# Vector engine stage schedule of the fast graph-attention layer: placement of the adjacency-bit combines and of the last row tile's ELU and residual update

A Trainium2 kernel in raw Bass, reviewed for correctness before it was run.

## The reference

~~~python
import numpy as np
import jax
import jax.numpy as jnp
def _softmax(x, axis=-1):
    return jax.nn.softmax(x, axis=axis)
def _gelu(x):
    return jax.nn.gelu(x, approximate=True)
def _silu(x):
    return jax.nn.silu(x)
def _sigmoid(x):
    return jax.nn.sigmoid(x)
def _layernorm(x, axis=-1, eps=1e-05):
    m = jnp.mean(x, axis=axis, keepdims=True)
    v = jnp.var(x, axis=axis, keepdims=True)
    return (x - m) / jnp.sqrt(v + eps)
def _scatter_add(tgt, idx, src, axis=0):
    return tgt.at[idx].add(src)
def _segment_sum(src, seg, n):
    return jax.ops.segment_sum(src, seg, n)
kernel_name = 'mk_adj_preln_d2_adj_r2_4a2ce2'
def setup_inputs(seed: int=0):
    np.random.seed(seed)
    _w = jnp.asarray
    def _rec_inputs():
        import jax
        import jax.numpy as jnp
        _gk = jax.random.key(seed)
        x = -0.0005207 + 1.001 * jax.random.normal(jax.random.fold_in(_gk, 1), (4096, 128), jnp.float32)
        _w = (1.0 + jnp.arange(4096, dtype=jnp.float32)) ** (-0.5)
        _w = _w / _w.mean()
        _pij = jnp.clip(0.000488281 * _w[:, None] * _w[None, :], 0.0, 1.0)
        _a = jax.random.uniform(jax.random.fold_in(_gk, 2), (4096, 4096)) < _pij
        adj = _a.astype(jnp.int32)
        return (x, adj)
    x, adj = _rec_inputs()
    def _L0_gnn_setup():
        import jax, jax.numpy as jnp
        import numpy as np
        ALPHA = 0.2
        MASK_VAL = -9000000000000000.0
        key = jax.random.key(seed)
        k1, k2, k3, k4 = jax.random.split(key, 4)
        N, Fin, Fout = (4096, 128, 128)
        h = jax.random.normal(k1, (N, Fin), dtype=jnp.float32)
        adj = jax.random.randint(k2, (N, N), 0, 2, dtype=jnp.int32)
        W = jax.random.normal(k3, (Fin, Fout), dtype=jnp.float32) * 0.06
        a = jax.random.normal(k4, (2 * Fout, 1), dtype=jnp.float32) * 0.06
        return {'h': h, 'adj': adj, 'W': W, 'a': a}
    _L0_gnn_all = _L0_gnn_setup()
    _L0_gnn_in = {k: v for k, v in _L0_gnn_all.items() if k in ('W', 'a')}
    del _L0_gnn_all
    def _L1_gnn_setup():
        import jax, jax.numpy as jnp
        import numpy as np
        ALPHA = 0.2
        NEG_FILL = -9000000000000000.0
        key = jax.random.key(seed)
        k_h, k_adj, k_W, k_a = jax.random.split(key, 4)
        N, D_IN, D_OUT = (4096, 128, 128)
        h = jax.random.normal(k_h, (N, D_IN), dtype=jnp.float32)
        adj = jax.random.randint(k_adj, (N, N), 0, 2, dtype=jnp.int32)
        W = jax.random.normal(k_W, (D_IN, D_OUT), dtype=jnp.float32) * (1.414 * np.sqrt(2.0 / (D_IN + D_OUT)))
        a = jax.random.normal(k_a, (2 * D_OUT, 1), dtype=jnp.float32) * (1.414 * np.sqrt(2.0 / (2 * D_OUT + 1)))
        return {'h': h, 'adj': adj, 'W': W, 'a': a}
    _L1_gnn_all = _L1_gnn_setup()
    _L1_gnn_in = {k: v for k, v in _L1_gnn_all.items() if k in ('W', 'a')}
    del _L1_gnn_all
    return {'x': x, 'adj': adj, 'L0_gnn_W': _L0_gnn_in['W'], 'L0_gnn_a': _L0_gnn_in['a'], 'L1_gnn_W': _L1_gnn_in['W'], 'L1_gnn_a': _L1_gnn_in['a']}
def reference(x, adj, L0_gnn_W, L0_gnn_a, L1_gnn_W, L1_gnn_a):
    import jax
    import jax.numpy as jnp
    def _L0_gnn_ref(h, adj, W, a):
        import jax, jax.numpy as jnp
        import numpy as np
        ALPHA = 0.2
        MASK_VAL = -9000000000000000.0
        Fout = W.shape[1]
        Wh = h @ W
        a1, a2 = (a[:Fout, 0], a[Fout:, 0])
        e = (Wh @ a1)[:, None] + (Wh @ a2)[None, :]
        e = jnp.where(e > 0, e, ALPHA * e)
        e = jnp.where(adj > 0, e, MASK_VAL)
        attention = jax.nn.softmax(e, axis=1)
        h_prime = attention @ Wh
        return jax.nn.elu(h_prime)
    def _L1_gnn_ref(h, adj, W, a):
        import jax, jax.numpy as jnp
        import numpy as np
        ALPHA = 0.2
        NEG_FILL = -9000000000000000.0
        d_out = W.shape[1]
        Wh = h @ W
        Wh1 = Wh @ a[:d_out]
        Wh2 = Wh @ a[d_out:]
        e = Wh1 + Wh2.T
        e = jnp.where(e > 0, e, ALPHA * e)
        scores = jnp.where(adj > 0, e, NEG_FILL)
        attention = jax.nn.softmax(scores, axis=1)
        h_prime = attention @ Wh
        return jax.nn.elu(h_prime)
    h = jnp.maximum(_layernorm(x, axis=-1), 0.0)
    x = x + _L0_gnn_ref(h, adj, L0_gnn_W, L0_gnn_a)
    h = jnp.maximum(_layernorm(x, axis=-1), 0.0)
    x = x + _L1_gnn_ref(h, adj, L1_gnn_W, L1_gnn_a)
    return x
_drawn_inputs = setup_inputs
def setup_inputs(seed=0):
    import zlib
    import numpy as np
    out = dict(_drawn_inputs(seed))
    spreads = {}
    factors = {}
    for name, (base, spread) in spreads.items():
        noise = np.random.default_rng([zlib.crc32(name.encode()), seed]).standard_normal(out[name].shape)
        drawn = base * np.exp(spread * noise) if base else spread * noise
        out[name] = jnp.asarray(drawn.astype(out[name].dtype))
    for name, factor in factors.items():
        out[name] = (out[name] * factor).astype(out[name].dtype)
    return out
~~~

## The kernel before

This version passed the check below.

Parts that the change does not touch are left out, as marked.

~~~python
from contextlib import ExitStack
import concourse.bass as bass
from concourse import mybir
P = 128
ALPHA = 0.2
MASKED = 9.0e15
EPS = 1e-5
BYTES = 4
GROUP = BYTES * P
BITS = (0x08, 0x10, 0x20, 0x40)
BIT_VALUE = (2.0 ** -6, 2.0 ** -5, 2.0 ** -3, 2.0)
ALL_BITS = 0x78787878
BLOCK_TILES = 4
BLOCK = BLOCK_TILES * P
LOW_SCALE = 2048.0
T_MAX = 6.0
V_BOUND = 10.0
DEN_UNIT = 16.0
TINY = 1e-30
HUGE = 1e30
ALU = mybir.AluOpType
ACT = mybir.ActivationFunctionType
AX = mybir.AxisListType
# ... lines 24 to 32 left out
class Ticks:
    def __init__(self, eng, semaphore, step):
        self.eng, self.semaphore, self.step = eng, semaphore, step
        self.value = eng.alloc_register()
        eng.reg_mov(self.value, step)
    def wait(self, value):
        if isinstance(value, int):
            return self.eng.wait_ge(self.semaphore, value)
        self.eng.wait_ge(self.semaphore, self.value)
        self.eng.reg_add(self.value, self.value, self.step)
def fast_layer(nc, layer, x_in, adj, w_in, a_in, out, mem):
    first = layer == 0
    n = adj.shape[0]
    tiles = n // P
    blocks = n // BLOCK
    groups = n // GROUP
    words = n // BYTES // P
    assert blocks == groups == words == 8
    HALF = n // 2
    W = 2 * (P + 1)
# ... lines 53 to 56 left out
    with ExitStack() as ctx:
        def sem(name):
            return ctx.enter_context(nc.semaphore(f"layer{layer}_{name}"))
# ... lines 60 to 77 left out
        tmp = take(tiles)
        h_sum = take(blocks)
        col = take(12)
        n2, root, c_v, k_v, h_total = (col[:, k:k + 1] for k in range(5))
# ... lines 82 to 100 left out
        PAIR = 2 * (P + 1) + 2
# ... lines 102 to 108 left out
        X_PARTS = 4
# ... lines 110 to 147 left out
        POOL, SCALAR = 0, 1
        POOL_TILE = 2
        ACT_TILES = (0, 1, 3)
        dve_bytes = ((0, 1), (0,)) if first else ((0,), (0,))
        act_bytes = [[byte for byte in range(BYTES) if byte not in mine] for mine in dve_bytes]
        def compared(by, b, g):
            whole, odd = g // 2, g % 2
            per_pair = len(by[0]) + len(by[1])
            return b * (groups // 2 * per_pair) + (whole * per_pair + len(by[0]) + odd * len(by[1]))
        def act_tile(b, k):
            return b * 3 + (ACT_TILES.index(k % BLOCK_TILES) + 3 * (k // BLOCK_TILES))
        def prologue_steps(eng, step):
            with eng.Fori(0, blocks // 2 - 2) as i:
                for r in range(2):
                    step(i * 2 + r, i, r)
            for c in range(blocks - 4, blocks):
                step(c, c // 2, c % 2)
        def stages(eng, stage):
            stage(-1, 1, first, first, True, False)
            stage(0, 0, first, first, True, True)
            with eng.Fori(0, blocks // 2 - 2) as i:
                stage(i * 2 + 1, 1, first, first, True, True)
                stage(i * 2 + 2, 0, first, first, True, True)
            stage(blocks - 3, 1, first, False, True, True)
            stage(blocks - 2, 0, False, False, True, True)
            stage(blocks - 1, 1, False, False, False, True)
        with nc.Block() as block:
            @block.sync
            def _(sp):
                sp.dma_start(w_sb, w_in).then_inc(loaded, 16)
                sp.dma_start(a_rep, a_in.rearrange("c o -> o c").broadcast_to([P, 2 * P])).then_inc(loaded, 16)
                if first:
# ... lines 180 to 193 left out
                    for who, tile in ((SCALAR, 0), (POOL, POOL_TILE)):
                        for h in range(2):
                            load(who, tile, h)
                    with sp.Fori(0, blocks - 1) as b:
                        load_for_act(b * 4 + 1, act_tile(b, 1))
                        load_for_pool(b * 4 + (4 + POOL_TILE), b + 1, 0)
                        load_for_act(b * 4 + 3, act_tile(b, 3))
                        load_for_pool(b * 4 + (4 + POOL_TILE), b + 1, 1)
                        load_for_act(b * 4 + 4, act_tile(b, 4))
                    load_for_act(tiles - 3, act_tile(blocks - 1, 1))
                    load_for_act(tiles - 1, act_tile(blocks - 1, 3))
                else:
                    with sp.Fori(0, blocks) as b:
                        sp.wait_ge(x_done, b * BLOCK_TILES + BLOCK_TILES)
                        sp.dma_start(out[bass.ds(b * BLOCK, BLOCK), :].rearrange("(t p) f -> p t f", p=P),
                                     x_sb[:, bass.ds(b * BLOCK_TILES, BLOCK_TILES), :]).then_inc(stored, 16)
                    sp.wait_ge(stored, 16 * blocks)
            @block.gpsimd
            def _(pool):
                if first:
                    arrived = [Ticks(pool, adj_in[POOL][h], 16) for h in range(2)]
                    with pool.Fori(0, blocks) as m:
                        pool.wait_ge(transposed, m * 4 + (POOL_TILE - 4 + 3))
                        for h in range(2):
# ... lines 218 to 222 left out
            def _(pe):
# ... lines 224 to 228 left out
                def transpose_h(c, r):
                    pe.wait_ge(norm_ready, c + 1)
                    for k in range(BLOCK_TILES):
                        last = nc.tensor.transpose(pro[:, 0, k * P:(k + 1) * P], norm[r][:, k * P:(k + 1) * P], ident[:, :])
                    last.then_inc(h_psum, 1)
# ... lines 234 to 239 left out
                def project(c, i, r):
                    if first and not isinstance(c, int):
                        if r == 0:
                            transpose_adj(i, SCALAR, i * 2 + 2)
                    elif first and c == blocks - 4:
                        transpose_adj(POOL_TILE, POOL, 2)
                    elif first and c == blocks - 3:
                        transpose_adj(3, SCALAR, 6)
                    pe.wait_ge(hT_ready, c + 1)
                    pe.wait_ge(v_ready, c + 1)
                    for b in range(BYTES):
                        o = (b % 2) * (P + 1)
                        nc.tensor.matmul(acc[:, r, b // 2, o:o + P + 1], hT[r][:, b::BYTES], wx, start=True, stop=True)
                    for k in range(BLOCK_TILES):
                        last = nc.tensor.matmul(acc[:, r, k // 2, W + k % 2:W + k % 2 + 1], hT[r][:, k * P:(k + 1) * P],
                                                wa[:, 0:1], start=True, stop=True)
                    last.then_inc(projected, 1)
                    if not (isinstance(c, int) and c == blocks - 1):
                        transpose_h(c + 1, 1 - r)
                    pe.wait_ge(s_kept, c + 1)
# ... lines 260 to 266 left out
                pe.reg_mov(masks_built.value, groups + 1)
                pe.reg_mov(sums_read.value, BLOCK_TILES + 1)
                pe.wait_ge(ready, 1)
                def multiply(b, r, k, group_range):
                    if 0 in group_range:
                        sums_read.wait(b * BLOCK_TILES + (k + 1))
                    for g in group_range:
                        if k == 0:
# ... lines 275 to 282 left out
                    if groups - 1 in group_range:
                        last.then_inc(acc_done, 1)
                def stage(b, r, transposing, ahead, building, multiplying):
                    for k in range(BLOCK_TILES):
                        if transposing:
                            tile = b * BLOCK_TILES + (2 * BLOCK_TILES + k)
                            if k == POOL_TILE:
                                transpose_adj(tile, POOL, b * 2 + 6)
                            else:
                                transpose_adj(tile, SCALAR, b * 6 + 2 * (act_tile(2, k) + 1))
                        if not multiplying:
                            multiply(0, 0, 0, range(max(2 * k - 1, 0), 2 * k + 1 if k < BLOCK_TILES - 1 else groups))
                        elif isinstance(b, int) and b == 0 and k == 0:
                            pass
                        else:
                            multiply(b, r, k, range(groups))
                stages(pe, stage)
            @block.scalar
            def _(act):
# ... lines 302 to 307 left out
                nc.scalar.activation(std, var, ACT.Sqrt).then_inc(std_ready, 1)
                if not first:
                    weight_norm()
                act.sem_inc(s_kept, 1)
# ... lines 312 to 325 left out
                def copy_out(c, i, r):
# ... lines 327 to 332 left out
                    for k, slope in enumerate((1.0, ALPHA)):
                        nc.scalar.activation(exps[r][:, k, :], t_low[r], ACT.Exp, scale=slope).then_inc(exp_t, 1)
                    if not (isinstance(c, int) and c == blocks - 1):
                        relu(c + 1, 1 - r)
                    if first:
                        if not isinstance(c, int):
                            pack(i + 1, i, (r,))
                        elif c >= blocks - 2:
                            pack(3, 3, (r,))
                    for k in range(2):
# ... lines 343 to 354 left out
                act.wait_ge(ready, 1)
                def stage(b, r, transposing, ahead, building, multiplying):
                    def compare(g):
                        if not building or g >= groups:
                            return
                        below_t = masks[1 - r][1][:, g, :].bitcast(I8).rearrange("p (i b) -> p b i", b=BYTES)
# ... lines 361 to 364 left out
                    def pack_tile(k, halves=(0, 1)):
                        tile = b * BLOCK_TILES + (2 * BLOCK_TILES + k)
                        pack(b * 3 + act_tile(2, k), tile - (2 if k == 3 else 1), halves)
                    compare(0)
                    if transposing:
                        pack_tile(1, (1,) if multiplying else (0, 1))
                    compare(1)
                    compare(2)
                    for k in range(BLOCK_TILES):
                        tile = b * BLOCK_TILES + k
                        if multiplying:
                            act.wait_ge(den_steps, tile * 6 + 3)
                            nc.scalar.activation(fill, mean_rep, ACT.Copy, scale=flag).then_inc(fill_ready, 1)
                        if ahead and k == 2:
                            pack_tile(BLOCK_TILES)
                        if ahead and k == 3:
                            pack_tile(BLOCK_TILES + 1, (0,))
                        compare(2 * k + 3)
                        compare(2 * k + 4)
                        if transposing and k < 2:
                            pack_tile(3, (k,))
                        if multiplying:
                            act.wait_ge(h_ready, tile + 3)
                            nc.scalar.activation(e_buf, h_buf, ACT.Relu, scale=-1.0).then_inc(e_neg, 1)
                            act.wait_ge(e_neg, tile + 1)
                            nc.scalar.activation(e_buf, e_buf, ACT.Exp, scale=-1.0).then_inc(e_ready, 1)
                        if building or multiplying:
                            act.wait_ge(ready, 1)
                stages(act, stage)
            @block.vector
            def _(dve):
# ... lines 396 to 417 left out
                def layer_norm():
                    for t in range(tiles):
                        if first and t % (tiles // X_PARTS) == 0:
                            dve.wait_ge(x_loaded[t * X_PARTS // tiles], 16)
                        last = nc.vector.bn_stats(stats[:, t, :], x_sb[:, t, :])
# ... lines 423 to 442 left out
                    nc.vector.tensor_scalar(tmp, tmp, -0.5, 1.5, ALU.mult, ALU.add).then_inc(ln, 1)
                    dve.wait_ge(ln, 12)
                    nc.vector.tensor_tensor(rstd, rstd, tmp, ALU.mult).then_inc(ln, 1)
                    dve.wait_ge(ln, 13)
                for step in (weights, layer_norm) if first else (layer_norm, weights):
                    step()
                def normalise(c, r):
                    for k in range(BLOCK_TILES):
                        t = c * BLOCK_TILES + k
                        last = nc.vector.tensor_scalar(norm[r][:, k * P:(k + 1) * P],
                                                       x_sb[:, bass.ds(t, 1), :].rearrange("p t f -> p (t f)"),
                                                       mean[:, bass.ds(t, 1)], rstd[:, bass.ds(t, 1)],
                                                       ALU.subtract, ALU.mult)
                    last.then_inc(norm_ready, 1)
                def combine(tile, step):
                    where = bits[:, :, bass.ds(tile * P, P)]
                    came = tr[:, step::4, :].bitcast(U32)
                    if step == 0:
                        dve.wait_ge(transposed, tile + 3)
                        nc.vector.tensor_scalar(where, came, word(BITS[0]), ALL_BITS, ALU.bitwise_and, ALU.bitwise_xor)\
                            .then_inc(combined, 1)
                    else:
                        dve.wait_ge(combined, tile * 4 + (step + 1))
                        nc.vector.scalar_tensor_tensor(where, came, word(BITS[step]), where, ALU.bitwise_and,
                                                       ALU.bitwise_xor).then_inc(combined, 1)
                def split(c, i, r):
                    j = c * BYTES
                    t_of = v_sb[r][:, :, P:2 * (P + 1):P + 1]
                    dve.wait_ge(v_ready, c + 3)
                    nc.vector.tensor_scalar(t_low[r].rearrange("p (a b) -> p a b", a=2), t_of, T_MAX, -T_MAX,
                                            ALU.min, ALU.max).then_inc(bounded, 1)
                    nc.vector.tensor_copy(s_col[:, bass.ds(c * BLOCK_TILES, BLOCK_TILES)].rearrange("p (a b) -> p a b", a=2),
                                          v_sb[r][:, :, W:W + 2])
                    nc.vector.tensor_copy(t_all[:, bass.ds(j, BYTES)].rearrange("p (a b) -> p a b", a=2), t_of)
                    if not (isinstance(c, int) and c >= blocks - 2):
                        normalise(c + 2, r)
                    dve.wait_ge(exp_t, c * 2 + 2)
                    nc.vector.tensor_tensor(exps[r], exps[r], gains[:, bass.ds(j, BYTES)].unsqueeze(1)
                                            .broadcast_to([P, 2, BYTES]), ALU.mult).then_inc(gained, 1)
                    dve.wait_ge(gained, c + 1)
                    nc.vector.tensor_scalar(scaled[r][:, :, :, P], exps[r], DEN_UNIT, None, ALU.mult)
                    v_of = v_sb[r][:, :, 0:2 * (P + 1)].rearrange("p a (b f) -> p a b f", b=2)[:, :, :, 0:P]
                    for k in range(2):
                        nc.vector.tensor_tensor(scaled[r][:, k, :, 0:P].rearrange("p (a b) f -> p a b f", a=2), v_of,
                                                exps[r][:, k, :].rearrange("p (a b) -> p a b", a=2).unsqueeze(3)
                                                .broadcast_to([P, 2, 2, P]), ALU.mult).then_inc(v_scaled, 1)
                    tile = i if not isinstance(c, int) else c - (blocks - 4) + POOL_TILE
                    if first and (r == 0 if not isinstance(c, int) else c < blocks - 2):
                        for step in range(4):
                            combine(tile, step)
                    for k in range(2):
                        dve.wait_ge(hi_ready, c * 2 + (k + 1))
                        nc.vector.scalar_tensor_tensor(parts[:, bass.ds(j, BYTES), k, P + 1:W],
                                                       parts[:, bass.ds(j, BYTES), k, 0:P + 1], -LOW_SCALE,
                                                       scaled[r][:, k, :, :], ALU.mult, ALU.add).then_inc(parts_ready, 1)
                if first:
                    dve.sem_inc(combined, 1)
                for c in range(2):
                    normalise(c, c)
                prologue_steps(dve, split)
                dve.wait_ge(hT_ready, blocks)
                nc.vector.reduce_sum(h_total, h_sum, AX.X).then_inc(head, 1)
                dve.wait_ge(head, 1)
                nc.vector.tensor_scalar(h_rep, h_total.broadcast_to([P, P]), 1.0 / n, None, ALU.mult).then_inc(head, 1)
                dve.wait_ge(parts_ready, 2 * blocks)
                nc.vector.tensor_scalar(neg_t, t_all, -1.0, None, ALU.mult)
                nc.vector.tensor_scalar(s_neg, s_col, 1.0 - ALPHA, 0.0, ALU.mult, ALU.min).then_inc(head, 1)
                nc.vector.tensor_scalar(tmp, s_col, ALPHA - 1.0, 0.0, ALU.mult, ALU.min).then_inc(head, 1)
                nc.vector.scalar_tensor_tensor(mean, t_all, -1.0, t_all, ALU.mult, ALU.max).then_inc(head, 1)
                dve.wait_ge(head, 5)
                nc.vector.tensor_scalar(mean, mean, T_MAX, None, ALU.is_le).then_inc(head, 1)
                dve.wait_ge(head, 6)
                nc.vector.tensor_reduce(mem["bad"][:, 2 * layer + 1:2 * layer + 2], mean, axis=AX.X, op=ALU.min)\
                    .then_inc(head, 1)
                dve.wait_ge(mean_psum, 1)
                nc.vector.tensor_copy(mean_rep, pro[:, 0, 0:P])
                dve.wait_ge(row_exp, 2)
                nc.vector.tensor_scalar(w4[:, :, 1], w4[:, :, 0], 1.0 / LOW_SCALE, None, ALU.mult).then_inc(head, 1)
                nc.vector.tensor_scalar(w4[:, :, 3], w4[:, :, 2], 1.0 / LOW_SCALE, None, ALU.mult).then_inc(head, 1)
                dve.wait_ge(head, 9)
                nc.vector.tensor_scalar(w4k, w4, k_v, None, ALU.mult).then_inc(ready, 1)
                dve.sem_inc(h_ready, 2)
                def stage(b, r, transposing, ahead, building, multiplying):
                    nxt = b * groups + groups
                    rows = bass.ds(b * BLOCK + BLOCK, BLOCK)
                    def compare(g):
                        below_t = masks[1 - r][1][:, g, :].bitcast(U8).rearrange("p (i b) -> p b i", b=BYTES)
                        for byte in dve_bytes[g % 2]:
                            j = BYTES * g + byte
                            nc.vector.tensor_scalar(below_t[:, byte, :], s_rows[:, rows], neg_t[:, j:j + 1],
                                                    float(BITS[g % 4]), ALU.is_lt, ALU.mult).then_inc(below, 1)
                    def cut_neg(g):
                        neg = masks[1 - r][1][:, g, :]
                        dve.wait_ge(below, compared(dve_bytes, b + 1, g))
                        dve.wait_ge(signed, compared(act_bytes, b + 1, g))
                        nc.vector.scalar_tensor_tensor(neg, neg, word(BITS[g % 4]), bits[:, g // 4, rows],
                                                       ALU.bitwise_and, ALU.bitwise_and).then_inc(neg_ready, 1)
                    def cut_pos(g):
                        dve.wait_ge(neg_ready, nxt + (g + 1))
                        nc.vector.scalar_tensor_tensor(masks[1 - r][0][:, g, :], bits[:, g // 4, rows],
                                                       word(BITS[g % 4]), masks[1 - r][1][:, g, :],
                                                       ALU.bitwise_and, ALU.bitwise_xor).then_inc(masks_ready, 1)
                    def row(k):
                        return b * BLOCK_TILES + k
                    def weigh_sums(k):
                        dve.wait_ge(acc_done, row(k) + 1)
                        w_t = w4[:, bass.ds(row(k), 1), :].rearrange("p t (a b) -> p (t a) b", a=2)
                        nc.vector.tensor_tensor(den4.rearrange("p (a b) -> p a b", a=2), acc[:, k % 2, :, P:W:P + 1], w_t,
                                                ALU.mult).then_inc(den_steps, 1)
                    def add_sums(k):
                        dve.wait_ge(den_steps, row(k) * 6 + 1)
                        nc.vector.reduce_sum(den, den4, AX.X).then_inc(den_steps, 1)
                    def guard(k):
                        dve.wait_ge(den_steps, row(k) * 6 + 2)
                        nc.vector.tensor_scalar(flag, den, 0.0, None, ALU.is_equal).then_inc(den_steps, 1)
                        nc.vector.tensor_scalar(den, den, TINY, None, ALU.max).then_inc(den_steps, 1)
                    def invert(k):
                        dve.wait_ge(den_steps, row(k) * 6 + 4)
                        nc.vector.reciprocal(rec, den).then_inc(den_steps, 1)
                    def row_factors(k):
                        wk_t = w4k[:, bass.ds(row(k), 1), :].rearrange("p t k -> p (t k)")
                        dve.wait_ge(den_steps, row(k) * 6 + 5)
                        nc.vector.tensor_scalar(w4r, wk_t, rec, None, ALU.mult).then_inc(den_steps, 1)
                    def average(k, m):
                        o = (m % 2) * (P + 1)
                        if m == 0:
                            dve.wait_ge(den_steps, row(k) * 6 + 6)
                            dve.wait_ge(fill_ready, row(k) + 1)
                        else:
                            dve.wait_ge(h_steps, row(k) * 3 + m)
                        nc.vector.scalar_tensor_tensor(h_buf, acc[:, k % 2, m // 2, o:o + P], w4r[:, m:m + 1],
                                                       h_buf if m else fill, ALU.mult, ALU.add)\
                            .then_inc(h_steps if m < 3 else h_ready, 1)
                    def elu(k):
                        dve.wait_ge(e_ready, row(k) + 1)
                        nc.vector.scalar_tensor_tensor(e_buf, e_buf, -1.0, h_buf, ALU.add, ALU.max).then_inc(up_ready, 1)
                    def update(k):
                        x_t = x_sb[:, bass.ds(row(k), 1), :].rearrange("p t f -> p (t f)")
                        dve.wait_ge(up_ready, row(k) + 1)
                        nc.vector.tensor_tensor(x_t, x_t, e_buf, ALU.add).then_inc(x_done, 1)
                    def build(g, *steps):
                        if building and g < groups:
                            for step in steps:
                                step(g)
                    def combine_tile(k, step):
                        if transposing and k < BLOCK_TILES:
                            combine(b * BLOCK_TILES + (2 * BLOCK_TILES + k), step)
                    combine_tile(0, 0)
                    build(0, compare)
                    combine_tile(0, 1)
                    build(0, cut_neg)
                    combine_tile(0, 2)
                    build(0, cut_pos)
                    combine_tile(0, 3)
                    for k in range(BLOCK_TILES):
                        g = 2 * k + 1
                        if multiplying:
                            weigh_sums(k)
                        build(g, compare)
                        if multiplying:
                            add_sums(k)
                            if k:
                                elu(k - 1)
                            guard(k)
                            if k:
                                update(k - 1)
                            invert(k)
                        build(g, cut_neg)
                        if multiplying:
                            row_factors(k)
                        combine_tile(k + 1, 0)
                        for m in range(4):
                            if multiplying:
                                average(k, m)
                            if m < 3:
                                combine_tile(k + 1, m + 1)
                        build(g, cut_pos)
                        build(g + 1, compare, cut_neg, cut_pos)
                    if multiplying:
                        elu(BLOCK_TILES - 1)
                        update(BLOCK_TILES - 1)
                stages(dve, stage)
def general_layer(nc, layer, x_in, adj, w_in, a_in, out, x_sb, ident, room, psum):
    n = adj.shape[0]
    tiles = n // P
    with ExitStack() as ctx:
        def sem(name):
            return ctx.enter_context(nc.semaphore(f"general{layer}_{name}"))
        at = [0, 0]
        def take(words, part=1):
            at[part] += words
            return room[part][:, at[part] - words:at[part]]
        adj_tile = take(n, 0).bitcast(I32)
        score = take(n, 0)
        prob = take(n, 0)
        t_rows = take(n, 0)
        v_all = take(n, 0).rearrange("p (t f) -> p t f", f=P)
        probT = take(n, 0).rearrange("p (t i) -> p t i", i=P)
        w_ext = take(P + 2)
        a_rep = take(2 * P)
        products = take(2 * P)
        wa2_rep = take(P)
        s_all = take(tiles)
        norm_tile = take(P)
        hT = take(P)
        norm = score.rearrange("p (t f) -> p t f", f=P)
        squares = prob.rearrange("p (t f) -> p t f", f=P)
        out_tile = take(P)
        pos = take(P)
        neg = take(P)
        mean = take(tiles)
        var = take(tiles)
        std = take(tiles)
        rstd = take(tiles)
        tmp = take(tiles)
        row_max = take(1)
        neg_max = take(1)
        row_sum = take(1)
        recip = take(1)
        _, psH, psV, psT, psP, psO = psum[0], psum[1], psum[2], psum[3], psum[4:6], psum[6]
        loaded = sem("loaded")
        wa_steps = sem("wa_steps")
        ln = sem("ln")
        norm_ready = sem("norm_ready")
        std_ready = sem("std_ready")
        h_transposed = sem("h_transposed")
        hT_ready = sem("hT_ready")
        projected = sem("projected")
        kept = sem("kept")
        adj_loaded = sem("adj_loaded")
        sc = sem("sc")
        exp_done = sem("exp_done")
        p_transposed = sem("p_transposed")
        probT_ready = sem("probT_ready")
        product = sem("product")
        ep = sem("ep")
        elu_exp = sem("elu_exp")
        stored = sem("stored")
        SC_STEPS, EP_STEPS = 8, 6
        groups = tiles // 4
        with nc.Block() as block:
            @block.gpsimd
            def _(pool):
                if layer == 0:
                    pool.dma_start(x_sb[:, :, :], x_in.rearrange("(t p) f -> p t f", p=P)).then_inc(loaded, 16)
                pool.dma_start(w_ext[:, 0:P], w_in).then_inc(loaded, 16)
                pool.dma_start(a_rep, a_in.rearrange("c o -> o c").broadcast_to([P, 2 * P])).then_inc(loaded, 16)
            @block.sync
            def _(sp):
                with sp.Fori(0, tiles) as i:
                    sp.wait_ge(sc, i * SC_STEPS + 1)
                    sp.dma_start(adj_tile, adj[bass.ts(i, P), :]).then_inc(adj_loaded, 16)
                if layer == 1:
                    sp.wait_ge(ep, tiles * EP_STEPS + 1)
                    sp.dma_start(out.rearrange("(t p) f -> p t f", p=P), x_sb[:, :, :]).then_inc(stored, 16)
                    sp.wait_ge(stored, 16)
            @block.tensor
            def _(pe):
                pe.wait_ge(loaded, 48 if layer == 0 else 32)
                pe.wait_ge(wa_steps, 4)
                with pe.Fori(0, tiles) as i:
                    pe.wait_ge(norm_ready, i + 1)
                    nc.tensor.transpose(psH[:, 0:P], norm_tile, ident[:, :]).then_inc(h_transposed, 1)
                    pe.wait_ge(hT_ready, i + 1)
                    nc.tensor.matmul(psV[:, 0:P + 2], hT, w_ext, start=True, stop=True)
                    nc.tensor.matmul(psT[:, 0:P], wa2_rep, hT, start=True, stop=True).then_inc(projected, 1)
                pe.sem_inc(product, 1)
                with pe.Fori(0, tiles) as i:
                    pe.wait_ge(exp_done, i + 1)
                    for g in range(groups):
                        if g < 2:
                            pe.wait_ge(probT_ready, i * groups + 1)
                        else:
                            pe.wait_ge(probT_ready, i * groups + g)
                        for k in range(4):
                            j = 4 * g + k
                            last = nc.tensor.transpose(psP[g % 2][:, k * P:(k + 1) * P],
                                                       prob[:, j * P:(j + 1) * P], ident[:, :])
                        last.then_inc(p_transposed, 1)
                    pe.wait_ge(probT_ready, i * groups + (groups + 1))
                    pe.wait_ge(ep, i * EP_STEPS + 1)
                    for j in range(tiles):
                        last = nc.tensor.matmul(psO[:, 0:P], probT[:, j, :], v_all[:, j, :],
                                                start=(j == 0), stop=(j == tiles - 1))
                    last.then_inc(product, 1)
            @block.scalar
            def _(act):
                act.wait_ge(ln, 6)
                nc.scalar.activation(std, var, ACT.Sqrt).then_inc(std_ready, 1)
                with act.Fori(0, tiles) as i:
                    act.wait_ge(h_transposed, i + 1)
                    nc.scalar.activation(hT, psH[:, 0:P], ACT.Relu).then_inc(hT_ready, 1)
                act.sem_inc(probT_ready, 1)
                with act.Fori(0, tiles) as i:
                    act.wait_ge(sc, i * SC_STEPS + (SC_STEPS + 1))
                    nc.scalar.activation(prob, score, ACT.Exp, bias=neg_max, accum_out=row_sum).then_inc(exp_done, 1)
                    act.wait_ge(product, i + 1)
                    for g in range(groups):
                        act.wait_ge(p_transposed, i * groups + (g + 1))
                        nc.scalar.activation(probT[:, 4 * g:4 * g + 4, :], psP[g % 2][:, 0:4 * P].rearrange("p (t i) -> p t i", i=P),
                                             ACT.Copy).then_inc(probT_ready, 1)
                    act.wait_ge(ep, i * EP_STEPS + 4)
                    nc.scalar.activation(neg, neg, ACT.Exp).then_inc(elu_exp, 1)
            @block.vector
            def _(dve):
                def run(count, base, signal, ops):
                    for k, op in enumerate(ops):
                        op().then_inc(signal, 1)
                        dve.wait_ge(signal, base + (count + k + 1))
                dve.wait_ge(loaded, 48 if layer == 0 else 32)
                for c in range(2):
                    nc.vector.tensor_tensor(products[:, c * P:(c + 1) * P], w_ext[:, 0:P], a_rep[:, c * P:(c + 1) * P],
                                            ALU.mult).then_inc(wa_steps, 1)
                dve.wait_ge(wa_steps, 2)
                nc.vector.reduce_sum(w_ext[:, P:P + 2], products.rearrange("p (c f) -> p c f", c=2), AX.X).then_inc(wa_steps, 1)
                dve.wait_ge(wa_steps, 3)
                nc.vector.tensor_copy(wa2_rep, w_ext[:, P + 1:P + 2].broadcast_to([P, P])).then_inc(wa_steps, 1)
                per_row = lambda v: v.unsqueeze(2).broadcast_to([P, tiles, P])
                run(0, 0, ln, [
                    lambda: nc.vector.reduce_sum(mean, x_sb[:, :, :], AX.X),
                    lambda: nc.vector.tensor_scalar(mean, mean, 1.0 / P, None, ALU.mult),
                    lambda: nc.vector.tensor_tensor(norm, x_sb[:, :, :], per_row(mean), ALU.subtract),
                    lambda: nc.vector.tensor_tensor(squares, norm, norm, ALU.mult),
                    lambda: nc.vector.reduce_sum(var, squares, AX.X),
# ... lines 767 to 811 left out
def build(nc, x, adj, w0, a0, w1, a1, out):
    n = adj.shape[0]
    tiles = n // P
    with ExitStack() as ctx:
        def sb(name, shape, dtype):
            return ctx.enter_context(nc.sbuf_tensor(name, shape, dtype))
        def sem(name):
            return ctx.enter_context(nc.semaphore(name))
# ... lines 820 to 839 left out
        psum = ctx.enter_context(nc.psum_tensor("psum", [P, 8, 512], F32))
# ... lines 841 to 876 left out
INPUTS = ["x", "adj", "L0_gnn_W", "L0_gnn_a", "L1_gnn_W", "L1_gnn_a"]
def kernel(**inputs):
# ... lines 879 to 883 left out
    for name in INPUTS:
        arrays[f"in_{name}"] = np.ascontiguousarray(inputs[name])
        a = arrays[f"in_{name}"]
        args.append(nc.dram_tensor(f"in_{name}", a.shape, mybir.dt.from_np(a.dtype), kind="ExternalInput").ap())
    shape = inputs["x"].shape
    args.append(nc.dram_tensor("out_x", shape, F32, kind="ExternalOutput").ap())
# ... lines 890 to 893 left out
~~~

## The change

The change reorders the Vector engine's work inside each block stage. The four combine steps for a stage's first adjacency tile move into the k = 3 slot of the stage before, interleaved with the averages, under the existing `ahead` flag; only the opening stage still combines its own first tile up front. The ELU and residual update of a block's last row tile move into the next stage, between the first group's mask steps, so the engine has independent work while the Scalar engine computes the exponential. The last block keeps its ELU and update at the end.

~~~diff
--- before.py
+++ after.py
@@ -584,17 +584,21 @@
                         if building and g < groups:
                             for step in steps:
                                 step(g)
                     def combine_tile(k, step):
-                        if transposing and k < BLOCK_TILES:
+                        if transposing if k < BLOCK_TILES else ahead:
                             combine(b * BLOCK_TILES + (2 * BLOCK_TILES + k), step)
-                    combine_tile(0, 0)
+                    before = multiplying and not (isinstance(b, int) and b == 0)
+                    if not multiplying:
+                        for step in range(4):
+                            combine_tile(0, step)
                     build(0, compare)
-                    combine_tile(0, 1)
+                    if before:
+                        elu(-1)
                     build(0, cut_neg)
-                    combine_tile(0, 2)
+                    if before:
+                        update(-1)
                     build(0, cut_pos)
-                    combine_tile(0, 3)
                     for k in range(BLOCK_TILES):
                         g = 2 * k + 1
                         if multiplying:
                             weigh_sums(k)
@@ -617,9 +621,9 @@
                             if m < 3:
                                 combine_tile(k + 1, m + 1)
                         build(g, cut_pos)
                         build(g + 1, compare, cut_neg, cut_pos)
-                    if multiplying:
+                    if isinstance(b, int) and b == blocks - 1:
                         elu(BLOCK_TILES - 1)
                         update(BLOCK_TILES - 1)
                 stages(dve, stage)
 def general_layer(nc, layer, x_in, adj, w_in, a_in, out, x_sb, ident, room, psum):
~~~

## The check

The check is the build for the chip, then a run in the instruction-level simulator with its race detector on. The run must end, and the outputs must be finite and agree with the reference within bounds. The ways it can end:

A. it passes
B. a data race: two accesses to the same memory (SBUF, PSUM or DRAM) that nothing orders, a PSUM bank conflict among them
C. a semaphore race: a wait that different increments can meet, or an increment or clear that is not ordered with a wait and can change what the wait sees
D. deadlock or hang: instructions wait on each other for ever, whether the build finds the cycle, the simulator stops, or the run times out
E. NaN or inf turns up in an output or on the way
F. wrong values: finite, but they differ from the reference by more than the check allows
G. a read of memory that was never written or still holds another tile's data, or an access out of bounds
H. the build refuses the kernel: no space, an operand or instruction that the hardware rules do not allow, or a check of the builder such as low-precision accumulation
I. the chip stops the program with an error

## The review, before the run

**Combine coverage.** `ahead` is true for b = -1..4 when `first`, and `transposing` for b = -1..5. Tile 4 is combined at the start of stage -1, and slot `combine_tile(4, …)` of stage b takes tile 4b+12. Tiles 8, 12, …, 28 are each done once and in order. The `combined` counts (`tile * 4 + (step + 1)`) still line up. In layer 1 both flags are false, so nothing is combined. Safe.

**Moved ELU and update.** `before` is false for b = -1 and b = 0, and true for the register b and for 5, 6, 7. `elu(-1)` waits `e_ready >= 4b`, which is the old row(3)+1 of the previous block. `update(-1)` waits on `up_ready` for `elu(-1)`, which reads `h_buf`, and precedes the next `average(0, 0)` in DVE order, so `h_buf` is read before it is overwritten. ACT rewrites `e_buf` only after the next `h_ready`, which comes after the update. Block 7 keeps its own tail. `x_done` still totals 32, and the output DMA only waits a little longer. Safe.

**Mask buffers.** `compare(0)` of stage b overwrites masks that PE read in stage b-1. `weigh_sums(3)` of the earlier stage has already waited `acc_done` for that block's last multiply, so removing the stage-end `elu(3)` loses no ordering. Safe.

**`bits`.** The early combine writes columns of tile 4b+12. The cuts of stage b read block b+1, tiles 4b+4..4b+7. These are disjoint.

**Steady-state wait on `transposed`.** In stage b ≥ 0, k = 3, DVE waits for tile 4b+12. PE transposes that tile first thing in stage b+1, after `multiply(b, r, 3, …)`. That multiply needs masks already built and an accumulator half already freed, and `weigh_sums(3)` has already waited for it. ACT packs the tile at its own k = 2. No cycle here.

**The same wait in stage -1.** This place deserves the least trust. It runs as `stage(-1, 1, first, first, True, False)`, so in layer 0 `ahead` is true, `building` is true and `multiplying` is false. The DVE order at k = 3, where g = 7, is:

1. `build(7, compare)`
2. `build(7, cut_neg)`
3. `combine_tile(4, 0)`, then steps 1 to 3
4. `build(7, cut_pos)`

Item 3 is `combine` with tile = -4 + 8 + 4 = 8, so it executes `dve.wait_ge(transposed, tile + 3)`, that is `transposed >= 11`. The other waits on this semaphore (ACT's first pack, the Pool's `m * 4 + (POOL_TILE - 4 + 3)`) fit two initial counts. Tiles 0..7 therefore bring it to 10, and only the transpose of tile 8 gives 11.

PE transposes tile 8 at stage 0, k = 0. PE is in order, and before that it must finish stage -1, k = 3: `multiply(0, 0, 0, range(5, 8))`. There is no row tile to average in this stage; PE is already multiplying block 0 with masks as they are built. Group 7 waits on `masks_built` for the eighth mask. The body of that wait is not shown, but `pe.reg_mov(masks_built.value, groups + 1)` fits one count per group with no head start. The only increment of `masks_ready` shown is the one in `cut_pos`.

`cut_pos(7)` is item 4, behind the combine. DVE waits for PE's transpose of tile 8, and PE waits for DVE's positive mask of group 7. ACT and Pool cannot supply either count. Even without the count argument, the group 7 matmul needs `masks[0][0][:, 7, :]`, which that same `cut_pos` writes.

The old code had no such edge. At k = 3 `combine_tile(4, …)` was skipped, and tile 8 was combined at the start of stage 0, after all eight masks were out. Moving `build(g, cut_pos)` ahead of the combine in stage -1, or deferring tile 8 there, would break the cycle.

**Others.** No shape, dtype or numeric formula changes, and no operand is new to the builder. No race is visible before the stall.

Chances: A 3%, B 1%, C 1%, D 93%, E 0.5%, F 0.5%, G 0.5%, H 0.3%, I 0.2%.

Forecast: D

## The result

The version deadlocked.

~~~text
DeadlockException: Deadlock detected!
simulate(): machine quiescent with 28 timeline(s) still parked — deadlock:
  core 0 I-10413: parked on SemWait { wait: SyncWait { sync_type: semaphore, id: 134, ant_name: Some("layer0_packed_act"), wait_mode: sem_ge_reg, wait_value: None, wait_reg: Some("SP_tmp_135") }, receive_overhead_ns: 0 }
  core 0 I-207: parked on SemWait { wait: SyncWait { sync_type: semaphore, id: 135, ant_name: Some("layer0_transposed"), wait_mode: sem_ge_reg, wait_value: None, wait_reg: Some("Pool_tmp_204") }, receive_overhead_ns: 8 }
  core 0 I-2558: parked on SemWait { wait: SyncWait { sync_type: semaphore, id: 135, ant_name: Some("layer0_transposed"), wait_mode: sem_ge_imm, wait_value: Some(11), wait_reg: None }, receive_overhead_ns: 4 }
  core 0 I-3649: parked on SemWait { wait: SyncWait { sync_type: semaphore, id: 135, ant_name: Some("layer0_transposed"), wait_mode: sem_ge_imm, wait_value: Some(11), wait_reg: None }, receive_overhead_ns: 7 }
  core 0 I-3651: parked on DeviceAcquire { device: Engine { engine: DVE, component: WAIT_STAGE }, role: OTHER, parts: DeviceParts { mask: 65535, mode: 0 } }
  core 0 I-3653: parked on DeviceAcquire { device: Engine { engine: DVE, component: WAIT_STAGE }, role: OTHER, parts: DeviceParts { mask: 65535, mode: 0 } }
  core 0 I-3655: parked on DeviceAcquire { device: Engine { engine: DVE, component: WAIT_STAGE }, role: OTHER, parts: DeviceParts { mask: 65535, mode: 0 } }
  core 0 I-3657: parked on DeviceAcquire { device: Engine { engine: DVE, component: WAIT_STAGE }, role: OTHER, parts: DeviceParts { mask: 65535, mode: 0 } }
  core 0 I-3658: parked on DeviceAcquire { device: Engine { engine: DVE, component: WAIT_STAGE }, role: OTHER, parts: DeviceParts { mask: 65535, mode: 0 } }
  core 0 I-3659: parked on DeviceAcquire { device: Engine { engine: DVE, component: WAIT_STAGE }, role: OTHER, parts: DeviceParts { mask: 65535, mode: 0 } }
  core 0 I-3661: parked on DeviceAcquire { device: Engine { engine: DVE, component: WAIT_STAGE }, role: OTHER, parts: DeviceParts { mask: 65535, mode: 0 } }
  core 0 I-486: parked on DeviceAcquire { device: Engine { engine: PE, component: WAIT_STAGE }, role: OTHER, parts: DeviceParts { mask: 65535, mode: 0 } }
  core 0 I-486: parked on SemWait { wait: SyncWait { sync_type: semaphore, id: 140, ant_name: Some("layer0_masks_ready"), wait_mode: sem_ge_imm, wait_value: Some(8), wait_reg: None }, receive_overhead_ns: 29 }
  core 0 I-487: parked on DeviceAcquire { device: Engine { engine: PE, component: WAIT_STAGE }, role: OTHER, parts: DeviceParts { mask: 65535, mode: 0 } }
[cut]
~~~

## The repair

A later version passed the same check. Against the failing version:

~~~diff
--- before.py
+++ after.py
@@ -608,26 +608,31 @@
                             if k:
                                 elu(k - 1)
                             guard(k)
                             if k:
                                 update(k - 1)
                             invert(k)
                         build(g, cut_neg)
                         if multiplying:
                             row_factors(k)
-                        combine_tile(k + 1, 0)
+                        late = not multiplying and k == BLOCK_TILES - 1
+                        if not late:
+                            combine_tile(k + 1, 0)
                         for m in range(4):
                             if multiplying:
                                 average(k, m)
-                            if m < 3:
+                            if m < 3 and not late:
                                 combine_tile(k + 1, m + 1)
                         build(g, cut_pos)
                         build(g + 1, compare, cut_neg, cut_pos)
+                        if late:
+                            for step in range(4):
+                                combine_tile(k + 1, step)
                     if isinstance(b, int) and b == blocks - 1:
                         elu(BLOCK_TILES - 1)
                         update(BLOCK_TILES - 1)
                 stages(dve, stage)
 def general_layer(nc, layer, x_in, adj, w_in, a_in, out, x_sb, ident, room, psum):
     n = adj.shape[0]
     tiles = n // P
     with ExitStack() as ctx:
         def sem(name):
~~~

## Which parts matter

Each of these was run through the same check:

- only the part of the repair at lines 617 to 617 (from `combine_tile(k + 1, 0)`) of the failing version: deadlocked, as before
- the repair without its part at lines 621 to 621 (from `if m < 3:`) of the failing version: deadlocked, as before
- the repair without its part at lines 625 to 625 (from `if isinstance(b, int) and b == blocks - 1:`) of the failing version: deadlocked, as before

## Why

**The fault.** The change made `combine_tile` accept slot 4 whenever `ahead` holds: `if transposing if k < BLOCK_TILES else ahead:`. The opening stage is `stage(-1, 1, first, first, True, False)`, so in layer 0 it now combines tile 8 at k = 3, since b * 4 + 8 + 4 with b = -1 is 8. In that stage PE is still multiplying block 0 with masks that DVE is building. The early combine sits in front of the last of those masks.

**Code order.**
- DVE, stage -1, k = 3, g = 7: `build(g, cut_neg)`, then `combine_tile(k + 1, 0)`, then steps 1 to 3, then `build(g, cut_pos)`. Step 0 executes `dve.wait_ge(transposed, tile + 3)`, which is 11. The only increment of `masks_ready` shown for group 7 is in the `cut_pos` that follows.
- PE: stage -1 ends with `multiply(0, 0, 0, range(5, 8))`. Tile 8 is transposed only at stage 0, k = 0, by `transpose_adj(tile, SCALAR, ...)`.

DVE therefore waits for a transpose that stands behind PE's group 7 matmuls, and PE waits for a mask that stands behind DVE's combine. Groups 0 to 6 give `masks_ready` 7.

The tool shows both ends. I-486 is parked on `layer0_masks_ready` with 8. I-3649 is parked on `layer0_transposed` with 11, followed by a row of instructions held in the DVE `WAIT_STAGE`. The waits on `layer0_packed_act` (register `SP_tmp_135`) and on `layer0_transposed` (register `Pool_tmp_204`) look like consequences.

The old code skipped slot 4 and combined tile 8 at the top of stage 0, after all eight masks were out.

**The repair.** `late = not multiplying and k == BLOCK_TILES - 1` holds only in the opening stage's last slot. There all four combine steps move behind `build(g, cut_pos)`. DVE now signals the eighth mask before it waits for tile 8, so PE can finish and transpose it. This removes the cycle and does not merely silence the check. Other stages keep the early combine, and that version passed.

**The parts.** The runs show that the first piece alone is not enough and that each of the other two is needed; the first defines `late`, which they use. Before tile 8, `combined` stands at 1 + 8 * 4 = 33. The runs' messages are not printed, so the causes below are read from the code.
- Only the guard on step 0: step 1 waits for `tile * 4 + (step + 1)` = 34, and nothing ever runs step 0. DVE stops before `cut_pos(7)`.
- Without the guard on `if m < 3`: step 0 is placed after `cut_pos`, but step 1 still comes before it and waits for 34. DVE blocks on itself.
- Without the trailing loop: the mask goes out, but tile 8 is never combined. Tile 9's step 1 needs 38 and at most 34 can be there, so DVE stops there at the latest.

The moved `elu(-1)` and `update(-1)` have nothing to do with it: they do not run in stage -1, and they remain unchanged in the passing version.

**Not settled.** I-2558 waits on the same semaphore for the same value, 11. ACT's `pack_tile(BLOCK_TILES + 1, (0,))` passes 8 as the second argument of `pack` in stage -1, which fits, but the body of `pack` is left out. ACT's last compare, group 7, comes before that point in its code, so such a wait would not hold back the mask.

## On a chip

It would hang on a chip as well, because the cycle lies in the program order of two engines and not in a rule of the checker. The Trainium skill, "TensorE: Matmul & The Clock Gate", says VectorE's queue is strict FIFO and that matmuls stay in program order; its page "Debugging Trainium Hangs" lists an unsatisfiable set of semaphore waits as a cause of hangs. No chip run is shown.

## The review in hindsight

The review named the fault and the letter. The step that decided it was taking the opening stage apart from the steady state: it put numbers into `tile` for b = -1, obtained `transposed >= 11`, and listed the DVE order at k = 3 with `cut_pos` for group 7 behind the combine. It then placed PE's transpose of tile 8 behind `multiply(0, 0, 0, range(5, 8))`.

Two counts rested on code left out, and the tool's output fits both: the head start of two on `transposed`, since the wait for 11 was not met, and one `masks_ready` count per group, seen as the wait for 8. The review also backed the second with a data argument that needed no count, the group 7 matmul reading the mask that this `cut_pos` writes.

Its remark that deferring tile 8, or moving `build(g, cut_pos)` ahead of the combine, would break the cycle matches the repair. Its reading of the steady-state wait as free of cycles agrees with the repaired version, which keeps that order and passes. One thing it did not spell out is that, if tile 8 is deferred, all four combine steps must go behind `cut_pos`, because `combined` chains them; it offered no detailed repair, so this is a gap and not an error.

## What to carry to other kernels

When work is moved into an earlier stage of a software pipeline, trace the opening and closing stages separately. A wait that is harmless in the steady state can, in the opening stage, come before a signal that the awaited engine needs first. For each moved wait, find the instruction that satisfies it, list what its engine must do first, and check that none of that needs a signal placed after the wait. When a step in a chain counted by a semaphore is moved later, check that the steps that wait on its count stay behind it and that none is dropped: each partial version of this repair that was run still deadlocked.
